# A change to a kernel

A Trainium2 kernel in raw Bass. Each change is traced through the code before it is run; then its result is given, and at the end why.

## The reference

~~~python
import numpy as np
import jax
import jax.numpy as jnp
def _softmax(x, axis=-1):
    return jax.nn.softmax(x, axis=axis)
def _gelu(x):
    return jax.nn.gelu(x, approximate=True)
def _silu(x):
    return jax.nn.silu(x)
def _sigmoid(x):
    return jax.nn.sigmoid(x)
def _layernorm(x, axis=-1, eps=1e-05):
    m = jnp.mean(x, axis=axis, keepdims=True)
    v = jnp.var(x, axis=axis, keepdims=True)
    return (x - m) / jnp.sqrt(v + eps)
def _scatter_add(tgt, idx, src, axis=0):
    return tgt.at[idx].add(src)
def _segment_sum(src, seg, n):
    return jax.ops.segment_sum(src, seg, n)
kernel_name = 'mk_adj_preln_d1_adj_r2_3937d6'
def setup_inputs(seed: int=0):
    np.random.seed(seed)
    _w = jnp.asarray
    def _rec_inputs():
        import jax
        import jax.numpy as jnp
        _gk = jax.random.key(seed)
        x = 7.22e-05 + 1 * jax.random.normal(jax.random.fold_in(_gk, 1), (8, 2048, 128), jnp.float32)
        _a = jax.random.bernoulli(jax.random.fold_in(_gk, 2), 0.000976562, (2048, 2048))
        _a = jnp.logical_or(_a, jnp.swapaxes(_a, -1, -2))
        _a = jnp.logical_or(_a, jnp.eye(2048, dtype=bool))
        _af = _a.astype(jnp.float32)
        _af = _af * jax.random.uniform(jax.random.fold_in(_gk, 3), (2048, 2048), jnp.float32, 0.05, 0.119748)
        adj = _af
        return (x, adj)
    x, adj = _rec_inputs()
    def _L0_gnn_setup():
        import jax, jax.numpy as jnp
        import numpy as np
        B, N, F_IN, F_OUT = (8, 2048, 128, 128)
        key = jax.random.key(seed)
        k1, k2, k3 = jax.random.split(key, 3)
        H = jax.random.normal(k1, (B, N, F_IN), dtype=jnp.float32)
        W = jax.random.normal(k2, (F_IN, F_OUT), dtype=jnp.float32) * (1.0 / np.sqrt(F_IN))
        A = jax.random.normal(k3, (N, N), dtype=jnp.float32) * (1.414 * np.sqrt(2.0 / (N + N)))
        return {'H': H, 'W': W, 'A': A}
    _L0_gnn_all = _L0_gnn_setup()
    _L0_gnn_in = {k: v for k, v in _L0_gnn_all.items() if k in ('W',)}
    del _L0_gnn_all
    return {'x': x, 'adj': adj, 'L0_gnn_W': _L0_gnn_in['W']}
def reference(x, adj, L0_gnn_W):
    import jax
    import jax.numpy as jnp
    def _L0_gnn_ref(H, W, A):
        import jax, jax.numpy as jnp
        import numpy as np
        B, N, F_IN, F_OUT = (8, 2048, 128, 128)
        HW = jnp.einsum('bnf,fo->bno', H, W)
        A_norm = jax.nn.relu((A + A.T) * 0.5)
        D = jnp.sum(A_norm, axis=1)
        D_safe = jnp.where(D > 0, D, 1.0)
        d_inv_sqrt = jnp.where(D > 0, D_safe ** (-0.5), 0.0)
        DAD = d_inv_sqrt[:, None] * A_norm * d_inv_sqrt[None, :]
        L_norm = jnp.eye(N, dtype=H.dtype) - DAD
        out = jnp.einsum('nm,bmo->bno', L_norm, HW)
        return jax.nn.relu(out)
    h = jnp.maximum(_layernorm(x, axis=-1), 0.0)
    x = x + _L0_gnn_ref(h, L0_gnn_W, adj)
    return x
_drawn_inputs = setup_inputs
def setup_inputs(seed=0):
    import zlib
    import numpy as np
    out = dict(_drawn_inputs(seed))
    spreads = {}
    factors = {}
    for name, (base, spread) in spreads.items():
        noise = np.random.default_rng([zlib.crc32(name.encode()), seed]).standard_normal(out[name].shape)
        drawn = base * np.exp(spread * noise) if base else spread * noise
        out[name] = jnp.asarray(drawn.astype(out[name].dtype))
    for name, factor in factors.items():
        out[name] = (out[name] * factor).astype(out[name].dtype)
    return out
~~~

## The kernel

This version passes the check below. Parts that the changes do not touch are left out, as marked.

~~~python
from contextlib import ExitStack
import concourse.bass as bass
from concourse import mybir
from concourse.alu_op_type import AluOpType as ALU
F32 = mybir.dt.float32
F16 = mybir.dt.float16
U32 = mybir.dt.uint32
ACT = mybir.ActivationFunctionType
AX_X = mybir.AxisListType.X
P = 128
GRP = 4
WIDE = GRP * P
EPS = 1e-5
H_SCALE = 2.0 ** 10
W_SCALE = 2.0 ** 10
G_SCALE = 2.0 ** -16
L_EXP = 11
DVE_MIRRORS = [(1, 3), (1, 3), (1, 3), (1, 3), (1, 3), (1, 3)]
LN_BATCH = 2
LN_SLOTS = 4
LN_OPS = 5
LN_RING = 3
STAT_AHEAD = 11
LN_STEP = 1
SPARES = 2
LEAD = 6
PAIR = 2
IDLE_TURNS = (6, 8)
W_AT = (7, 10)
ADD_AT = (9, 12)
STORE_AT = (11, 14)
FIRST_W_AT = (3, 6)
FORM_AT = (1, 3, 5)
FORM_HI = (2, 4, 6)
FORM_LO = (3, 5, 7)
FORM_OUT = (5, 7, 9)
CHAIN_HI = (3, 4, 5)
CHAIN_LO = (4, 5, 6)
PAIR_AT = (4, 5)
SUM_AT = (2, 5, 6)
W_PART_AT = ((4, 3), (6, 3), (7, 4), (8, 4))
ACCS = 6
SUMS = 3
POOL_UNITS = (4, 6)
EARLY_LO = {6: [4, 5]}
DSV_AT = (9, 12)
LATE_H = -0.5
H_EARLY = [-8, -7, -6, -6, -5, -5, LATE_H, LATE_H]
FORM_SLOTS = 4
PLAIN_ACCS = 4
def gnn_layer(nc, x, adj, w, out):
    B, N, F = x.shape
    T = N // P
    G = T // GRP
    QUARTERS = B // PAIR
    UNITS = T // PAIR
    HALF = T // 2
    PLAIN = QUARTERS * G // 2
    SLOTS = T * PLAIN
    PLAIN_TILES = PLAIN * PAIR
    TILES = 2 * PLAIN_TILES
    STEPS = T * G // 2
    PIECES = G * T
    T3_FROM = PIECES - HALF
    ORDER = [1, 2, 6, 3, 5, 7, 4]
    PARTS = QUARTERS * len(ORDER)
    assert (QUARTERS, F, w.shape[1]) == (4, P, P)
    RSTD_SCALE = H_SCALE * F ** 0.5
# ... lines 69 to 72 left out
    def by_dve(s, k):
        p = pairs.index(s)
        return sum(len(ks) for ks in DVE_MIRRORS[:p]) + DVE_MIRRORS[p].index(k) + 1
    def by_act(s, k):
        p = pairs.index(s)
        return sum(GRP - len(ks) for ks in DVE_MIRRORS[:p]) + [c for c in range(GRP) if c not in DVE_MIRRORS[p]].index(k) + 1
    mirrors_at = {s: [p for p in pairs if done[p] == s] for s in range(len(steps))}
    FRONT = len(steps)
    x_step = [0, 0, 0, 0, 1, 1, 2, 2]
    stat_slot = [-10, -10, -10, -10, -9, -9, -8, -8]
    h_slot = H_EARLY
    h_slot += [13, 15, 18, 20, 23, 25, 28, 31]
    h_slot += [T * 2 + 1 + 4 * k for k in range(UNITS)] + [T * 4 + 1 + 4 * k for k in range(UNITS)]
    stat_slot += [max(h_slot[UNITS + k - k % LN_BATCH] - STAT_AHEAD, 0) + k % LN_BATCH for k in range(3 * UNITS)]
    pair_slot = {stat_slot[u]: u // LN_BATCH for u in range(UNITS + LN_BATCH - 1, QUARTERS * UNITS, LN_BATCH)}
    form_slot = [33 + 10 * i for i in range(HALF)]
    first_pair_slot = [T * (PLAIN - 1) + 2, T * (PLAIN - 1) + 7]
    h_at, stat_at = {}, {}
    for u in range(QUARTERS * UNITS):
        h_at.setdefault(h_slot[u], []).append(u)
        stat_at.setdefault(stat_slot[u], []).append(u)
    assert [u for slot in sorted(h_at) for u in h_at[slot]] == list(range(QUARTERS * UNITS))
    assert [u for slot in sorted(stat_at) for u in stat_at[slot]] == list(range(QUARTERS * UNITS))
    def tile_of(e):
        if e < PLAIN_TILES:
            s, b = e // PAIR, e % PAIR
            return PAIR * (s // 2) + b, s % 2
        q, c = (e - PLAIN_TILES) // 4, (e - PLAIN_TILES) % 4
        b, j = [(0, 0), (0, 1), (1, 1), (1, 0)][c]
        return PAIR * q + b, 2 + j
# ... lines 103 to 106 left out
    t_forms = nc.dram_tensor("t_forms", (3, HALF, P, 2 * WIDE), F16, kind="Internal").ap()
    with ExitStack() as ctx:
        def sb(name, shape, dt=F32):
            return ctx.enter_context(nc.sbuf_tensor(name, shape, dt))
        def sem(name):
            return ctx.enter_context(nc.semaphore(name))
        S = sb("S", [P, T, N])
        L16 = S[:].bitcast(F16)
        hbuf = sb("hbuf", [P, QUARTERS * UNITS, 2, WIDE], F16)
# ... lines 116 to 138 left out
        ps = ctx.enter_context(nc.psum_tensor("ps", [P, 8, WIDE], F32))
        p1_v, w_u = (work[:, i, :] for i in (2, 3))
        pair_buf = work[:, 0:2, :]
        def summed(q, k):
            return ps[:, part_bank(q, k), :]
        T_BANK, XN_BANK = 4, 5
        def x_buf(u, b0=0, b1=GRP):
            home = hbuf[:, u + 2 * UNITS if u < 2 * UNITS else u].rearrange("p c w -> p (c w)").bitcast(F32)
            return home[:, b0 * P:b1 * P]
        def xn_buf(u, b0=0, b1=GRP):
            return x_buf(u, b0, b1) if u < UNITS else ps[:, XN_BANK, b0 * P:b1 * P]
        def piece_of(t):
            if t < STEPS:
                return t % T, t // T
            if t >= T3_FROM:
                return t - T3_FROM, 3
            i, r = (t - STEPS) // 3, (t - STEPS) % 3
            return [(i, 2), (i + HALF, 2), (i + HALF, 3)][r]
        def upper(t):
            mt, g = piece_of(t)
            return L16[:, mt, (2 * g + 1) * WIDE:(2 * g + 2) * WIDE]
        def l_hi(t):
            return spare[:, t, :] if t < SPARES else upper(t - SPARES)
        def l_lo(t):
            mt, g = piece_of(t)
            return L16[:, mt, 2 * g * WIDE:(2 * g + 1) * WIDE]
        def s_piece(t):
            mt, g = piece_of(t)
            return S[:, mt, g * WIDE:(g + 1) * WIDE]
        def chain_of(name, i):
            return T3_FROM + i if name == "T3" else STEPS + 3 * i + ["B11", "B21", "B22"].index(name)
        def back_lo(f, i):
            return l_lo([T, 0, T + HALF][f] + i)
        def back_hi(f, i):
            if f == 2 and i >= HALF - SPARES:
                return upper(HALF + i)
            return upper([T, 0, T + HALF][f] + i)
        def b_operand(k, i):
            if k in (4, 5, 6):
                f = {5: 0, 6: 1, 4: 2}[k]
                return back_hi(f, i), back_lo(f, i)
            t = chain_of({1: "B11", 2: "B21", 3: "B22", 7: "T3"}[k], i)
            return l_hi(t), l_lo(t)
# ... lines 182 to 193 left out
        def a_operand(q, k, i):
            if k in (1, 2, 4):
                at = {1: 0, 2: 2, 4: 3}[k] * P
                return [hbuf[:, q * UNITS + i, part, at:at + P] for part in range(2)]
            a, c = {7: (0, 0), 5: (0, 1), 3: (1, 0), 6: (1, 1)}[k]
            return [a_home(q, a, part, i // 2)[:, i % 2, c * P:(c + 1) * P] for part in range(2)]
# ... lines 200 to 259 left out
        rstd_ready = sem("rstd_ready")
        xn2_ready = sem("xn2_ready")
        sum_ready = sem("sum_ready")
        prod_scaled = sem("prod_scaled")
        def wait_x(eng, u):
            if u < 2 * UNITS:
                eng.wait_ge(x_in[u], 16 * PAIR)
            else:
                eng.wait_ge(x2_in[u % 4], 16 * PAIR * ((u - 2 * UNITS) // 4 + 1))
        def wait_xn(eng, u):
            if u < UNITS:
                eng.wait_ge(xn_ready, u + 1)
            else:
                eng.wait_ge(xn2_ready, u - UNITS + 1)
        def wait_h_lo(eng, count):
            first, last = POOL_UNITS
            if first < count <= last:
                eng.wait_ge(h_lo_pool, count - first)
            else:
                eng.wait_ge(h_lo_ready, count if count <= first else count - (last - first))
        def acc_bank(e):
            if e < PLAIN_TILES:
                return e % PLAIN_ACCS
            q, c = (e - PLAIN_TILES) // 4, (e - PLAIN_TILES) % 4
            return part_bank(q, [2, 3, 7, 4][c])
        def part_at(q, k):
            return len(ORDER) * q + ORDER.index(k)
        def part_bank(q, k):
            return part_at(q, k) % ACCS
        def wait_sum(eng, e):
            if e < PLAIN_TILES:
                eng.wait_ge(acc_done, e + 1)
            else:
                q, c = (e - PLAIN_TILES) // 4, (e - PLAIN_TILES) % 4
                eng.wait_ge([c11_ready, c12_ready, c22_ready, c21_ready][c], q + 1)
        def wait_spilled(eng):
            for s in t_out:
                eng.wait_ge(s, 16 * 3 * HALF // FORM_SLOTS)
        def pair_in(r):
            q, k = r // len(ORDER), r % len(ORDER)
            if k < 2:
                return q * (UNITS // 2) + 2 + k
            return (q + 1) * (UNITS // 2) + PAIR_AT.index(k) if k in PAIR_AT and q + 1 < QUARTERS else None
        def w_at(r, i):
            q, k = r // len(ORDER), r % len(ORDER)
            if r == 0 and i in FIRST_W_AT:
                return [PLAIN_TILES - 2 + FIRST_W_AT.index(i)]
            if r == PARTS - 1 and i == HALF - 1:
                return [TILES - 2]
            tiles = [PLAIN_TILES + 4 * q + W_PART_AT.index((k, i))] if (k, i) in W_PART_AT else []
            if q and (k + len(ORDER), i) in W_PART_AT:
                tiles.append(PLAIN_TILES + 4 * (q - 1) + W_PART_AT.index((k + len(ORDER), i)))
            return tiles
        def taken_in(r):
            q, k = r // len(ORDER), r % len(ORDER)
            e = PLAIN_TILES + 4 * q
            if r == 1:
                return [e - 2, e - 1]
            if r == PARTS - 1:
                return [e + 1]
            return [e] if k == 5 else [e - 3 + k] if q and k < 3 else []
        def dsv_slot(e):
            g = tile_of(e)[1]
            return g % 2, g + 1
        block = ctx.enter_context(nc.Block())
        @block.sync
        def _(sp):
            def load_x(u):
                done = x_in[u] if u < 2 * UNITS else x2_in[u % 4]
                for i in range(PAIR):
                    sp.dma_start(x_buf(u, PAIR * i, PAIR * (i + 1)).rearrange("p (b f) -> p b f", b=PAIR),
                                 x_v[u // UNITS, u % UNITS, i]).then_inc(done, 16)
            def load_sums(e):
                b, g = tile_of(e)
                sp.dma_start(sums[:, e % SUMS, :].rearrange("p (i f) -> p i f", i=GRP),
                             x_rows[b, g]).then_inc(sums_in[e % SUMS], 16)
            def store_sums(e):
                b, g = tile_of(e)
                sp.wait_ge(sum_ready, e + 1)
                sp.dma_start(out_rows[b, g],
                             sums[:, e % SUMS, :].rearrange("p (i f) -> p i f", i=GRP)).then_inc(out_done[e % SUMS], 16)
            def load_adj(i, j):
                whole = (i, j) != steps[-1]
                for k0, done in [(0, adj_in[i][j])] if whole else [(0, adj_in[i][j]), (GRP // 2, adj_half)]:
                    k1 = GRP if whole else k0 + GRP // 2
                    sp.dma_start(S[:, GRP * i + k0:GRP * i + k1, j * WIDE:(j + 1) * WIDE],
                                 adj_v[i][:, k0:k1, j * WIDE:(j + 1) * WIDE]).then_inc(done, 16)
            sp.dma_start(w_raw, w).then_inc(w_in, 16)
            for s, (i, j) in enumerate(steps):
                load_adj(i, j)
                if i < j:
                    load_adj(j, i)
                for u in range(UNITS):
                    if x_step[u] == s:
                        load_x(u)
            for u in range(UNITS, 2 * UNITS):
                load_x(u)
            for e in range(SUMS):
                load_sums(e)
            def reload_x(k):
                sp.wait_ge(h_hi_ready, k + 1)
                wait_h_lo(sp, k + 1)
                if k >= 4:
                    sp.wait_ge(x2_in[k % 4], 16 * PAIR * (k // 4))
                load_x(2 * UNITS + k)
            def spill_form(n):
                sp.wait_ge(t_hi_ready, n + 1)
                sp.wait_ge(t_lo_ready, n + 1)
                sp.dma_start(t_forms[n % 3, n // 3], form16[:, n % FORM_SLOTS, :]).then_inc(t_out[n % FORM_SLOTS], 16)
            def reload_form(f):
                wait_spilled(sp)
                mt, g = piece_of([T, 0, T + HALF][f])
                lo, hi = slice(2 * g * WIDE, (2 * g + 1) * WIDE), slice((2 * g + 1) * WIDE, (2 * g + 2) * WIDE)
                back = t_forms[f].rearrange("i p (h c) -> h p i c", h=2)
                own = HALF - SPARES if f == 2 else HALF
                sp.dma_start(L16[:, mt:mt + own, hi], back[0, :, 0:own]).then_inc(t_in[f], 16)
                if own < HALF:
                    sp.dma_start(L16[:, T - SPARES:T, WIDE:2 * WIDE], back[0, :, own:HALF]).then_inc(t_in[f], 16)
                sp.dma_start(L16[:, mt:mt + HALF, lo], back[1]).then_inc(t_in[f], 16)
            def result(e):
                store_sums(e)
                if e + SUMS < TILES:
                    sp.wait_ge(out_done[e % SUMS], 16 * (e // SUMS + 1))
                    load_sums(e + SUMS)
            for k in range(UNITS):
                reload_x(k)
            for tau in range(SLOTS):
# ... lines 387 to 391 left out
                for i in range(HALF):
                    for f in range(3):
                        if form_slot[i] + FORM_OUT[f] == tau:
                            spill_form(3 * i + f)
            sp.wait_ge(acc_done, PLAIN_TILES - PAIR)
            reload_form(1)
            sp.wait_ge(acc_done, PLAIN_TILES)
# ... lines 399 to 405 left out
        def _(pool):
            nc.gpsimd.memset(ident[:], 0.0).then_inc(ident_zero, 1)
            nc.gpsimd.memset(mhalf[:], -0.5).then_inc(ident_zero, 1)
            pool.wait_ge(ident_zero, 2)
            nc.gpsimd.affine_select(out=ident[:], in_=ident[:], compare_op=ALU.not_equal, fill=1.0, base=0,
                                    pattern=[[-1, P]], channel_multiplier=1).then_inc(ident_ready, 1)
            def normalise(first):
                k = first // LN_BATCH
                slot = first % LN_SLOTS
                neg_mean, v, y, t = (lnt[:, k % LN_RING, i, :] for i in range(4))
                mean_e, m2_e, mean_o, m2_o = (stats[:, slot:slot + LN_BATCH, :, i].rearrange("p u b -> p (u b)")
                                              for i in (1, 2, 4, 5))
                at = LN_OPS * k
                pool.wait_ge(stats_ready, first + LN_BATCH)
                if first >= UNITS + LN_RING * LN_BATCH:
                    pool.wait_ge(xn2_ready, first - (LN_RING - 1) * LN_BATCH - UNITS)
                nc.gpsimd.tensor_tensor(t, mean_e, mean_o, ALU.subtract).then_inc(ln_halves, 1)
                nc.gpsimd.tensor_tensor(neg_mean, mean_e, mean_o, ALU.add).then_inc(ln_halves, 1)
                nc.gpsimd.tensor_tensor(v, m2_e, m2_o, ALU.add).then_inc(ln_halves, 1)
                pool.wait_ge(ln_halves, 6 * k + 1)
                nc.gpsimd.tensor_tensor(t, t, t, ALU.mult).then_inc(ln_halves, 1)
                pool.wait_ge(ln_halves, 6 * k + 2)
                nc.gpsimd.tensor_scalar(neg_mean, neg_mean, -0.5, 0.0, ALU.mult, ALU.add).then_inc(ln_halves, 1)
                pool.wait_ge(ln_halves, 6 * k + 4)
                nc.gpsimd.tensor_scalar(t, t, 0.25 * F, EPS * F, ALU.mult, ALU.add).then_inc(ln_halves, 1)
                pool.wait_ge(ln_halves, 6 * k + 6)
                nc.gpsimd.tensor_tensor(v, v, t, ALU.add).then_inc(ln_v_ready, 1)
                pool.wait_ge(ln_v_ready, k + 1)
                nc.gpsimd.tensor_tensor(y, v, mhalf[:], ALU.pow).then_inc(ln_chain, 1)
                pool.wait_ge(ln_chain, at + 1)
                nc.gpsimd.tensor_tensor(t, v, y, ALU.mult).then_inc(ln_chain, 1)
                pool.wait_ge(ln_chain, at + 2)
                nc.gpsimd.tensor_tensor(t, t, y, ALU.mult).then_inc(ln_chain, 1)
                pool.wait_ge(ln_chain, at + 3)
                nc.gpsimd.tensor_scalar(t, t, -0.5 * RSTD_SCALE, 1.5 * RSTD_SCALE, ALU.mult, ALU.add).then_inc(ln_chain, 1)
                pool.wait_ge(ln_chain, at + 4)
                nc.gpsimd.tensor_tensor(y, y, t, ALU.mult).then_inc(ln_chain, 1)
                pool.wait_ge(ln_chain, at + 5)
                if first >= UNITS:
                    nc.gpsimd.tensor_tensor(neg_mean, neg_mean, y, ALU.mult).then_inc(rstd_ready, 1)
                    return
                for u in range(first, first + LN_BATCH):
                    for b in range(GRP):
                        c = (u - first) * GRP + b
                        last = nc.gpsimd.tensor_scalar(xn_buf(u, b, b + 1), x_buf(u, b, b + 1), neg_mean[:, c:c + 1],
                                                       y[:, c:c + 1], ALU.add, ALU.mult)
                    last.then_inc(xn_raw if POOL_UNITS[0] <= u < POOL_UNITS[1] else xn_ready, 1)
                    if not POOL_UNITS[0] <= u < POOL_UNITS[1]:
                        continue
                    pool.wait_ge(xn_raw, u - POOL_UNITS[0] + 1)
                    nc.gpsimd.tensor_scalar(xn_buf(u), xn_buf(u), 0.0, None, ALU.max).then_inc(xn_ready, 1)
            def scale_rows(g):
                if g >= 2:
                    pool.wait_ge(prod_taken, PLAIN_TILES - PAIR * (4 - g) + PAIR)
                nc.gpsimd.tensor_tensor(
                    dsv[:, g % 2, :].rearrange("p (i f) -> p i f", i=GRP),
                    svec[:].unsqueeze(1).to_broadcast([P, GRP, P]),
                    dpos[:, GRP * g:GRP * (g + 1)].unsqueeze(2).to_broadcast([P, GRP, P]),
                    ALU.mult).then_inc(dsv_ready, 1)
            def add_x(e):
                pool.wait_ge(prod_taken, e + 1)
                pool.wait_ge(sums_in[e % SUMS], 16 * (e // SUMS + 1))
                nc.gpsimd.tensor_tensor(sums[:, e % SUMS, :], res[:, e % 2, :], sums[:, e % SUMS, :],
                                        ALU.add).then_inc(sum_ready, 1)
            def split_h_lo(u):
                pool.wait_ge(h_hi_ready, u + 1)
                nc.gpsimd.tensor_tensor(hbuf[:, u, 1, :], xn_buf(u), hbuf[:, u, 0, :], ALU.subtract).then_inc(h_lo_pool, 1)
            for u in range(0, UNITS, LN_BATCH):
                normalise(u)
                for v in EARLY_LO.get(u, []):
                    split_h_lo(v)
            for tau in range(SLOTS):
                if tau in DSV_AT:
                    if tau == DSV_AT[0]:
                        pool.wait_ge(d_ready, 2)
                    scale_rows(DSV_AT.index(tau))
                if tau - LN_STEP in pair_slot:
# ... lines 483 to 491 left out
        def _(act):
            act.wait_ge(ident_ready, 1)
            nc.scalar.activation(gmax[:, 3:4], ident[:, 0:1], ACT.Sqrt)
            def relu_s(s, k):
                i, j = steps[s]
                n = GRP * j + k
                act.wait_ge(a_added, GRP * s + k + 1)
                piece = S[:, n, i * WIDE:(i + 1) * WIDE]
                nc.scalar.activation(piece, piece, ACT.Relu, accum_out=deg_part[:, n, i:i + 1]).then_inc(s_ready, 1)
            def take_mirror(s, k):
                i, j = steps[s]
                r = GRP * i + k
                act.wait_ge(m_turned, GRP * pairs.index(s) + k + 1)
                nc.scalar.activation(S[:, r, j * WIDE:(j + 1) * WIDE], ps[:, 4 + k, :], ACT.Copy,
                                     accum_out=deg_part[:, r, j:j + 1]).then_inc(m_taken_act, 1)
            def normalise(u):
                k = u // LN_BATCH
                neg_mean, y = (lnt[:, k % LN_RING, i, :] for i in (0, 2))
                act.wait_ge(rstd_ready, k - UNITS // LN_BATCH + 1)
                if u > UNITS:
                    wait_h_lo(act, u)
                for b in range(GRP):
                    c = u % LN_BATCH * GRP + b
                    last = nc.scalar.activation(xn_buf(u, b, b + 1), x_buf(u, b, b + 1), ACT.Relu,
                                                bias=neg_mean[:, c:c + 1], scale=y[:, c:c + 1])
                last.then_inc(xn2_ready, 1)
            def split_h_hi(u):
                wait_xn(act, u)
                nc.scalar.activation(hbuf[:, u, 0, :], xn_buf(u), ACT.Relu).then_inc(h_hi_ready, 1)
            def split_l_hi(t):
                if t >= SPARES:
                    act.wait_ge(l_lo_ready, t - SPARES + 1)
                mt, g = piece_of(t)
                if mt // GRP == g:
                    act.wait_ge(s_diag, mt + 1)
                if t >= T3_FROM:
                    act.wait_ge(t3_ready, t - T3_FROM + 1)
                    nc.scalar.activation(l_hi(t), s_piece(t), ACT.Copy).then_inc(l_hi_ready, 1)
                else:
                    nc.scalar.activation(l_hi(t), s_piece(t), ACT.Copy, scale=dneg[:, mt:mt + 1]).then_inc(l_hi_ready, 1)
            def scale_b12(i):
                b12 = s_piece(chain_of("T3", i))
                nc.scalar.activation(b12, b12, ACT.Copy, scale=dneg[:, i:i + 1]).then_inc(b12_ready, 1)
            def split_t_hi(n):
                act.wait_ge(t_ready, n + 1)
                if n >= FORM_SLOTS:
                    act.wait_ge(t_out[n % FORM_SLOTS], 16 * (n // FORM_SLOTS))
                nc.scalar.activation(form16[:, n % FORM_SLOTS, 0:WIDE], ps[:, T_BANK, :], ACT.Copy).then_inc(t_hi_ready, 1)
            def split_pair_hi(n):
                q, p = n // (UNITS // 2), n % (UNITS // 2)
                act.wait_ge(s_chain, 5 * (n + 1))
                if q:
                    act.wait_ge(part_done, part_at(q - 1, 3) + 1)
                else:
                    act.wait_ge(acc_done, PLAIN_TILES - PAIR)
                for a in range(2):
                    last = nc.scalar.activation(a_home(q, a, 0, p), pair_buf[:, :, 2 * a * P:2 * (a + 1) * P], ACT.Copy)
                last.then_inc(s_hi_ready, 1)
            def copy_p1(q):
                act.wait_ge(part_done, len(ORDER) * q + 1)
                if q:
                    act.wait_ge(c22_ready, q)
                else:
                    wait_spilled(act)
                nc.scalar.activation(p1_v, summed(q, 1), ACT.Copy).then_inc(p1_copied, 1)
            def split_g_hi(e):
                wait_sum(act, e)
                if e >= 2:
                    act.wait_ge(prod_done, e - 1)
                nc.scalar.activation(g16[:, e % 2, 0, :], ps[:, acc_bank(e), :], ACT.Copy,
                                     scale=G_SCALE).then_inc(g_hi_ready, 1)
            for s in range(len(steps)):
                for k in range(GRP):
                    relu_s(s, k)
                    for p in mirrors_at[s]:
                        if k not in DVE_MIRRORS[pairs.index(p)]:
                            take_mirror(p, k)
                for u in h_at.get(s - FRONT, []):
                    split_h_hi(u)
            act.wait_ge(deg_safe, 1)
            nc.scalar.activation(deg[:, 1, :], dsafe[:], ACT.Sqrt).then_inc(deg_root, 1)
            for u in h_at.get(LATE_H, []):
                split_h_hi(u)
            act.wait_ge(d_ready, 1)
            for t in range(LEAD):
                split_l_hi(t)
            for tau in range(SLOTS):
                s = tau // T
                if s and tau % T < PAIR:
                    split_g_hi(PAIR * (s - 1) + tau % T)
                if tau + LEAD < STEPS:
                    split_l_hi(tau + LEAD)
                for u in h_at.get(tau, []):
                    if u >= UNITS:
                        normalise(u)
                    split_h_hi(u)
                for i in range(HALF):
                    if form_slot[i] == tau:
                        scale_b12(i)
                    for f in range(3):
                        if form_slot[i] + FORM_HI[f] == tau:
# ... lines 593 to 617 left out
        def _(dve):
            def statistics(u):
                wait_x(dve, u)
                if u >= LN_SLOTS:
                    dve.wait_ge(ln_v_ready, (u - LN_SLOTS) // LN_BATCH + 1)
                for b in range(GRP):
                    last = nc.vector.bn_stats(stats[:, u % LN_SLOTS, b, :], x_buf(u, b, b + 1))
                last.then_inc(stats_ready, 1)
            def split_h_lo(u):
                dve.wait_ge(h_hi_ready, u + 1)
                nc.vector.scalar_tensor_tensor(hbuf[:, u, 1, :], xn_buf(u), 0.0, hbuf[:, u, 0, :], ALU.max,
                                               ALU.subtract).then_inc(h_lo_ready, 1)
            def add_transposed(s, k):
                i, j = steps[s]
                dve.wait_ge(a_turned, GRP * s + (k + 1 if i < j else GRP))
                piece = S[:, GRP * j + k, i * WIDE:(i + 1) * WIDE]
                nc.vector.tensor_tensor(piece, ps[:, k, :], piece, ALU.add).then_inc(a_added, 1)
            def take_mirror(s, k):
                i, j = steps[s]
                r = GRP * i + k
                dve.wait_ge(m_turned, GRP * pairs.index(s) + k + 1)
                nc.vector.tensor_scalar(S[:, r, j * WIDE:(j + 1) * WIDE], ps[:, 4 + k, :], 0.0, None, ALU.max, ALU.add,
                                        accum_out=deg_part[:, r, j:j + 1]).then_inc(m_taken_dve, 1)
            def take_diag(mt):
                d = S[:, mt, mt * P:(mt + 1) * P]
                nc.vector.scalar_tensor_tensor(d, ident[:], dminus[:, mt:mt + 1], d, ALU.mult, ALU.add).then_inc(s_diag, 1)
            def split_l_lo(t):
                dve.wait_ge(l_hi_ready, t + 1)
                if t >= T3_FROM:
                    nc.vector.tensor_tensor(l_lo(t), s_piece(t), l_hi(t), ALU.subtract).then_inc(l_lo_ready, 1)
                else:
                    mt = piece_of(t)[0]
                    nc.vector.scalar_tensor_tensor(l_lo(t), s_piece(t), dneg[:, mt:mt + 1], l_hi(t), ALU.mult,
                                                   ALU.subtract).then_inc(l_lo_ready, 1)
# ... lines 652 to 664 left out
            def third_form(i):
                mt = i + HALF
                dve.wait_ge(t_ready, 3 * i + 1)
                b12 = s_piece(chain_of("T3", i))
                nc.vector.scalar_tensor_tensor(b12, s_piece(chain_of("B22", i)), dneg[:, mt:mt + 1], b12, ALU.mult,
                                               ALU.subtract).then_inc(t3_ready, 1)
            def split_t_lo(n):
                dve.wait_ge(t_hi_ready, n + 1)
                nc.vector.tensor_tensor(form16[:, n % FORM_SLOTS, WIDE:2 * WIDE], ps[:, T_BANK, :],
                                        form16[:, n % FORM_SLOTS, 0:WIDE], ALU.subtract).then_inc(t_lo_ready, 1)
            def combine_pair(n):
                q, p = n // (UNITS // 2), n % (UNITS // 2)
                u = q * UNITS + 2 * p
                wait_h_lo(dve, UNITS * QUARTERS)
                if n:
                    dve.wait_ge(s_lo_ready, n)
                else:
                    wait_spilled(dve)
                nc.vector.tensor_tensor(pair_buf, hbuf[:, u:u + 2, 0, :], hbuf[:, u:u + 2, 1, :], ALU.add).then_inc(s_chain, 1)
                a11, a21, a12, a22 = (pair_buf[:, :, i * P:(i + 1) * P] for i in range(4))
                s3, s1, s4, s2 = a11, a21, a12, a22
# ... lines 686 to 693 left out
            def split_pair_lo(n):
                q, p = n // (UNITS // 2), n % (UNITS // 2)
                dve.wait_ge(s_hi_ready, n + 1)
                for a in range(2):
                    last = nc.vector.tensor_tensor(a_home(q, a, 1, p), pair_buf[:, :, 2 * a * P:2 * (a + 1) * P],
                                                   a_home(q, a, 0, p), ALU.subtract)
                last.then_inc(s_lo_ready, 1)
            def sum_c11(q):
                dve.wait_ge(p1_copied, q + 1)
                dve.wait_ge(part_done, part_at(q, 2) + 1)
                nc.vector.tensor_tensor(summed(q, 2), summed(q, 2), p1_v, ALU.add).then_inc(c11_ready, 1)
            def sum_w(q):
                dve.wait_ge(part_done, part_at(q, 6) + 1)
                if q:
                    dve.wait_ge(c21_ready, q)
                nc.vector.tensor_tensor(w_u, summed(q, 6), p1_v, ALU.add).then_inc(w_ready, 1)
            def sum_c12(q):
                dve.wait_ge(part_done, part_at(q, 5) + 1)
                dve.wait_ge(w_ready, q + 1)
                nc.vector.tensor_tensor(p1_v, summed(q, 5), w_u, ALU.add).then_inc(v_ready, 1)
                dve.wait_ge(v_ready, q + 1)
                nc.vector.tensor_tensor(summed(q, 3), summed(q, 3), p1_v, ALU.add).then_inc(c12_ready, 1)
            def sum_c22(q):
                dve.wait_ge(part_done, part_at(q, 7) + 1)
                nc.vector.tensor_tensor(w_u, summed(q, 7), w_u, ALU.add).then_inc(u_ready, 1)
                dve.wait_ge(u_ready, q + 1)
                nc.vector.tensor_tensor(summed(q, 7), summed(q, 7), p1_v, ALU.add).then_inc(c22_ready, 1)
            def sum_c21(q):
                dve.wait_ge(part_done, len(ORDER) * (q + 1))
                dve.wait_ge(u_ready, q + 1)
                nc.vector.tensor_tensor(summed(q, 4), summed(q, 4), w_u, ALU.add).then_inc(c21_ready, 1)
            def split_g_lo(e):
                dve.wait_ge(g_hi_ready, e + 1)
                nc.vector.scalar_tensor_tensor(g16[:, e % 2, 1, :], ps[:, acc_bank(e), :], G_SCALE, g16[:, e % 2, 0, :],
                                               ALU.mult, ALU.subtract).then_inc(g_lo_ready, 1)
            def take_product(e):
                dve.wait_ge(prod_done, e + 1)
                slot, count = dsv_slot(e)
                dve.wait_ge(dsv_ready, count)
                if e >= 2:
                    dve.wait_ge(sum_ready, e - 1)
                nc.vector.scalar_tensor_tensor(res[:, e % 2, :], ps[:, 6 + e % 2, :], 0.0, dsv[:, slot, :],
                                               ALU.max, ALU.mult).then_inc(prod_taken, 1)
            def finish_product(e):
                dve.wait_ge(prod_done, e + 1)
                slot, count = dsv_slot(e)
                dve.wait_ge(dsv_ready, count)
                dve.wait_ge(sum_ready, e)
                dve.wait_ge(sums_in[e % SUMS], 16 * (e // SUMS + 1))
                prod = ps[:, 6 + e % 2, :]
                nc.vector.tensor_tensor(prod, prod, dsv[:, slot, :], ALU.mult).then_inc(prod_scaled, 1)
                dve.wait_ge(prod_scaled, e - PLAIN_TILES + 1)
                nc.vector.scalar_tensor_tensor(sums[:, e % SUMS, :], prod, 0.0, sums[:, e % SUMS, :], ALU.max,
                                               ALU.add).then_inc(sum_ready, 1)
# ... lines 748 to 750 left out
            dve.wait_ge(w_summed, 1)
            nc.vector.tensor_scalar(w_sum, ps[:, 6, 0:P], 1e-30, None, ALU.max).then_inc(w_chain, 1)
            dve.wait_ge(w_chain, 3)
            nc.vector.tensor_scalar(w_sum.bitcast(U32), w_sum.bitcast(U32), 0x7F800000, None,
# ... lines 755 to 791 left out
            dve.wait_ge(max_turned, 1)
            nc.vector.reduce_max(top, ps[:, 4, 0:P], AX_X).then_inc(deg_chain, 1)
            dve.wait_ge(deg_chain, 4)
            nc.vector.tensor_tensor(t, t, y, ALU.mult).then_inc(deg_chain, 1)
# ... lines 796 to 806 left out
            nc.vector.tensor_scalar(dpos[:], y, unscale, 2.0 ** (64 - L_EXP), ALU.mult, ALU.mult).then_inc(d_ready, 1)
            dve.wait_ge(d_ready, 1)
            for tau in range(SLOTS):
                s = tau // T
                if tau == 0:
                    for t in range(LEAD):
                        if t == 4:
                            split_h_lo(6)
                            split_h_lo(7)
                        take_diag(t + 1)
                        split_l_lo(t)
                    nc.vector.tensor_scalar(npos[:], dneg[:], -1.0, None, ALU.mult).then_inc(d_ready, 1)
                if s and tau % T < PAIR:
                    split_g_lo(PAIR * (s - 1) + tau % T)
                if tau + LEAD < STEPS:
# ... lines 822 to 831 left out
                for i in range(HALF):
# ... lines 833 to 835 left out
                    for f in range(3):
                        if form_slot[i] + FORM_AT[f] == tau:
                            if i == 0 and f == 0:
                                dve.wait_ge(d_ready, 3)
                            if f == 0:
                                take_diag(HALF + i)
                                dve.wait_ge(s_diag, HALF + i + 1)
                            form_t(3 * i + f)
                            if f == 0:
# ... lines 845 to 888 left out
        def _(pe):
            pe.wait_ge(w_chain, 2)
            nc.tensor.matmul(ps[:, 6, 0:P], ones, w_abs, start=True, stop=True).then_inc(w_summed, 1)
            pe.wait_ge(ident_ready, 1)
            def turn_adj(s, k):
                i, j = steps[s]
                n = GRP * j + k
                if s:
                    pe.wait_ge(a_added, GRP * (s - 1) + k + 1)
                for q in range(GRP):
                    last = nc.tensor.transpose(ps[:, k, q * P:(q + 1) * P], S[:, GRP * i + q, n * P:(n + 1) * P], ident[:])
                last.then_inc(a_turned, 1)
            def turn_last(s):
                i, j = steps[s]
                for q in range(GRP):
                    if q == GRP // 2:
                        pe.wait_ge(adj_half, 16)
                    for k in range(GRP):
# ... lines 907 to 910 left out
                        if q == GRP - 1:
                            last.then_inc(a_turned, 1)
            def turn_mirror(s, k):
                i, j = steps[s]
                r, p = GRP * i + k, pairs.index(s)
                if p:
                    if k in DVE_MIRRORS[p - 1]:
                        pe.wait_ge(m_taken_dve, by_dve(pairs[p - 1], k))
                    else:
                        pe.wait_ge(m_taken_act, by_act(pairs[p - 1], k))
                for q in range(GRP):
                    last = nc.tensor.transpose(ps[:, 4 + k, q * P:(q + 1) * P], S[:, GRP * j + q, r * P:(r + 1) * P], ident[:])
                last.then_inc(m_turned, 1)
            for s, (i, j) in enumerate(steps):
                pe.wait_ge(adj_in[i][j], 16)
# ... lines 926 to 936 left out
            def keep_busy(bank, turns):
                for i in range(turns):
                    nc.tensor.matmul(ps[:, bank, :], hbuf[:, 0, 0, 0:P], hbuf[:, 0, 0, :], start=True, stop=True)
            pe.wait_ge(m_taken_dve, sum(len(ks) for ks in DVE_MIRRORS))
            pe.wait_ge(h_hi_ready, 1)
            keep_busy(7, IDLE_TURNS[0])
            pe.wait_ge(max_ready, 1)
            nc.tensor.transpose(ps[:, 4, 0:P], gmax[:, 0:1].to_broadcast([P, P]), ident[:]).then_inc(max_turned, 1)
            keep_busy(7, IDLE_TURNS[1])
            def products(s, mt):
                q, g = s // 2, s % 2
                u, t = q * UNITS + mt % UNITS, g * T + mt
                if s < 2:
                    pe.wait_ge(l_hi_ready, t + 1)
                if s % 2 == 0 and mt < UNITS:
                    wait_h_lo(pe, u + 1)
                for b in range(PAIR):
                    e = PAIR * s + b
                    if mt == 0 and e >= PLAIN_ACCS:
                        pe.wait_ge(g_lo_ready, e - PLAIN_ACCS + 1)
                    acc, at = ps[:, acc_bank(e), :], (mt // UNITS * PAIR + b) * P
                    nc.tensor.matmul(acc, hbuf[:, u, 0, at:at + P], l_hi(t), start=(mt == 0), stop=False)
                    nc.tensor.matmul(acc, hbuf[:, u, 1, at:at + P], l_hi(t), start=False, stop=False)
                if s < 2:
                    pe.wait_ge(l_lo_ready, t + 1)
                for b in range(PAIR):
                    acc, at = ps[:, acc_bank(PAIR * s + b), :], (mt // UNITS * PAIR + b) * P
                    last = nc.tensor.matmul(acc, hbuf[:, u, 0, at:at + P], l_lo(t), start=False, stop=(mt == T - 1))
                    if mt == T - 1:
                        last.then_inc(acc_done, 1)
            def part(q, k, i):
                starts, ends = i == 0, i == HALF - 1
                a_hi, a_lo = a_operand(q, k, i)
                b_hi, b_lo = b_operand(k, i)
                acc = ps[:, part_bank(q, k), :]
                nc.tensor.matmul(acc, a_hi, b_hi, start=starts, stop=False)
                nc.tensor.matmul(acc, a_hi, b_lo, start=False, stop=False)
                last = nc.tensor.matmul(acc, a_lo, b_hi, start=False, stop=ends)
                if ends:
                    last.then_inc(part_done, 1)
            def wait_part(q, k):
                r = part_at(q, k)
                if r < PLAIN_ACCS:
                    pe.wait_ge(g_lo_ready, PLAIN_TILES - PLAIN_ACCS + r + 1)
                elif r == T_BANK:
                    pe.wait_ge(t_lo_ready, 3 * HALF)
                elif r == XN_BANK:
                    wait_h_lo(pe, UNITS * QUARTERS)
                else:
                    q0, k0 = (r - ACCS) // len(ORDER), ORDER[(r - ACCS) % len(ORDER)]
                    if k0 in (1, 6, 5):
                        pe.wait_ge({1: p1_copied, 6: w_ready, 5: v_ready}[k0], q0 + 1)
                    else:
                        pe.wait_ge(g_lo_ready, PLAIN_TILES + 4 * q0 + [2, 3, 7, 4].index(k0) + 1)
                if q == 0 and k in (4, 5, 6):
                    f = {5: 0, 6: 1, 4: 2}[k]
                    pe.wait_ge(t_in[f], 48 if f == 2 else 32)
                if q == 0 and k == 1:
                    pe.wait_ge(l_lo_ready, T3_FROM)
            def multiply_w(e):
                pe.wait_ge(g_lo_ready, e + 1)
                if e == 0:
                    pe.wait_ge(w_chain, 8)
                if e >= 2:
                    pe.wait_ge(prod_taken if e - 2 < PLAIN_TILES else sum_ready, e - 1)
                for i in range(GRP):
                    acc, cols = ps[:, 6 + e % 2, i * P:(i + 1) * P], slice(i * P, (i + 1) * P)
                    nc.tensor.matmul(acc, g16[:, e % 2, 0, cols], w16[:, 0, :], start=True, stop=False)
                    nc.tensor.matmul(acc, g16[:, e % 2, 0, cols], w16[:, 1, :], start=False, stop=False)
                    last = nc.tensor.matmul(acc, g16[:, e % 2, 1, cols], w16[:, 0, :], start=False, stop=True)
                last.then_inc(prod_done, 1)
            for s in range(PLAIN):
                for mt in range(T):
                    products(s, mt)
                    if s and mt in W_AT:
                        multiply_w(PAIR * (s - 1) + W_AT.index(mt))
            for r in range(PARTS):
                q, k = r // len(ORDER), r % len(ORDER)
                wait_part(q, ORDER[k])
                for i in range(HALF):
                    if ORDER[k] in (3, 5, 6, 7) and i % 2 == 0:
                        pe.wait_ge(s_lo_ready, UNITS // 2 * q + i // 2 + 1)
# ... lines 1019 to 1024 left out
_INS = ["x", "adj", "L0_gnn_W"]
def kernel(**inputs):
# ... lines 1027 to 1032 left out
    for name in _INS:
        a = _np.ascontiguousarray(inputs[name])
        arrays[f"in_{name}_dram"] = a
        args.append(nc.dram_tensor(f"in_{name}_dram", a.shape, _mybir.dt.from_np(a.dtype), kind="ExternalInput").ap())
    x = arrays["in_x_dram"]
    out = nc.dram_tensor("out_0_dram", x.shape, _mybir.dt.from_np(x.dtype), kind="ExternalOutput").ap()
# ... lines 1039 to 1042 left out
~~~

## The check

Each version is built for the chip and then run in the instruction-level simulator with its race detector on. The run must end, and the outputs must be finite and agree with the reference within bounds. A version can fail by a data race, a semaphore race, a deadlock, NaN or inf, wrong values, a read of memory that it has not written, or a refusal by the build. The simulator fills memory that was never written with NaN and refuses most reads of bytes that still belong to an earlier tile. The race detector takes semaphore waits and drains, with what follows from them, as order. Queue order serves between TensorE's matmuls and transposes, except in the row-tile case below; on another engine it does not order a compute instruction's write after an earlier compute instruction's read, whatever the distance. It also counts as data races, when nothing orders them, two engines on one PSUM bank and 32-partition quadrant, reads included; two matmuls from different row tiles of one tiling mode into one bank and quadrant; and two Pool instructions in which different Q7 cores both read or both write the same 16 partitions, the cores being counted from each operand's start partition. A wait on an engine's compute instruction covers its earlier compute instructions. Most reads of SBUF or PSUM bytes last written under another tensor's name are refused, padding included.

## Change 1, to the kernel above

~~~diff
--- before.py
+++ after.py
@@ -42,10 +42,11 @@
 ACCS = 6
 SUMS = 3
 POOL_UNITS = (4, 6)
+EARLY = 6
+LATE_H = (8, 10)
 EARLY_LO = {6: [4, 5]}
 DSV_AT = (9, 12)
-LATE_H = -0.5
-H_EARLY = [-8, -7, -6, -6, -5, -5, LATE_H, LATE_H]
+H_EARLY = [-8, -7, -6, -6, -5, -5]
 FORM_SLOTS = 4
 PLAIN_ACCS = 4
 def gnn_layer(nc, x, adj, w, out):
@@ -78,13 +79,13 @@
         return sum(GRP - len(ks) for ks in DVE_MIRRORS[:p]) + [c for c in range(GRP) if c not in DVE_MIRRORS[p]].index(k) + 1
     mirrors_at = {s: [p for p in pairs if done[p] == s] for s in range(len(steps))}
     FRONT = len(steps)
-    x_step = [0, 0, 0, 0, 1, 1, 2, 2]
-    stat_slot = [-10, -10, -10, -10, -9, -9, -8, -8]
-    h_slot = H_EARLY
+    x_step = [0, 0, 0, 0, 1, 1]
+    stat_slot = [-10, -10, -10, -10, -9, -9, 0, 1]
+    h_slot = H_EARLY + list(LATE_H)
     h_slot += [13, 15, 18, 20, 23, 25, 28, 31]
     h_slot += [T * 2 + 1 + 4 * k for k in range(UNITS)] + [T * 4 + 1 + 4 * k for k in range(UNITS)]
     stat_slot += [max(h_slot[UNITS + k - k % LN_BATCH] - STAT_AHEAD, 0) + k % LN_BATCH for k in range(3 * UNITS)]
-    pair_slot = {stat_slot[u]: u // LN_BATCH for u in range(UNITS + LN_BATCH - 1, QUARTERS * UNITS, LN_BATCH)}
+    pair_slot = {stat_slot[u]: u // LN_BATCH for u in range(EARLY + LN_BATCH - 1, QUARTERS * UNITS, LN_BATCH)}
     form_slot = [33 + 10 * i for i in range(HALF)]
     first_pair_slot = [T * (PLAIN - 1) + 2, T * (PLAIN - 1) + 7]
     h_at, stat_at = {}, {}
@@ -146,10 +147,11 @@
             home = hbuf[:, u + 2 * UNITS if u < 2 * UNITS else u].rearrange("p c w -> p (c w)").bitcast(F32)
             return home[:, b0 * P:b1 * P]
         def xn_buf(u, b0=0, b1=GRP):
-            return x_buf(u, b0, b1) if u < UNITS else ps[:, XN_BANK, b0 * P:b1 * P]
+            return x_buf(u, b0, b1) if u < EARLY else ps[:, XN_BANK, b0 * P:b1 * P]
+        row_tiles = list(range(EARLY)) + list(range(UNITS, UNITS + EARLY)) + [m for m in range(T) if m % UNITS >= EARLY]
         def piece_of(t):
             if t < STEPS:
-                return t % T, t // T
+                return row_tiles[t % T], t // T
             if t >= T3_FROM:
                 return t - T3_FROM, 3
             i, r = (t - STEPS) // 3, (t - STEPS) % 3
@@ -167,12 +169,15 @@
             return S[:, mt, g * WIDE:(g + 1) * WIDE]
         def chain_of(name, i):
             return T3_FROM + i if name == "T3" else STEPS + 3 * i + ["B11", "B21", "B22"].index(name)
+        back_at = [(0, 1), (0, 0), (HALF, 1)]
         def back_lo(f, i):
-            return l_lo([T, 0, T + HALF][f] + i)
+            mt, g = back_at[f]
+            return L16[:, mt + i, 2 * g * WIDE:(2 * g + 1) * WIDE]
         def back_hi(f, i):
+            mt, g = back_at[f]
             if f == 2 and i >= HALF - SPARES:
-                return upper(HALF + i)
-            return upper([T, 0, T + HALF][f] + i)
+                g = 0
+            return L16[:, mt + i, (2 * g + 1) * WIDE:(2 * g + 2) * WIDE]
         def b_operand(k, i):
             if k in (4, 5, 6):
                 f = {5: 0, 6: 1, 4: 2}[k]
@@ -267,10 +272,10 @@
             else:
                 eng.wait_ge(x2_in[u % 4], 16 * PAIR * ((u - 2 * UNITS) // 4 + 1))
         def wait_xn(eng, u):
-            if u < UNITS:
+            if u < EARLY:
                 eng.wait_ge(xn_ready, u + 1)
             else:
-                eng.wait_ge(xn2_ready, u - UNITS + 1)
+                eng.wait_ge(xn2_ready, u - EARLY + 1)
         def wait_h_lo(eng, count):
             first, last = POOL_UNITS
             if first < count <= last:
@@ -349,10 +354,10 @@
                 load_adj(i, j)
                 if i < j:
                     load_adj(j, i)
-                for u in range(UNITS):
+                for u in range(EARLY):
                     if x_step[u] == s:
                         load_x(u)
-            for u in range(UNITS, 2 * UNITS):
+            for u in range(EARLY, 2 * UNITS):
                 load_x(u)
             for e in range(SUMS):
                 load_sums(e)
@@ -368,7 +373,7 @@
                 sp.dma_start(t_forms[n % 3, n // 3], form16[:, n % FORM_SLOTS, :]).then_inc(t_out[n % FORM_SLOTS], 16)
             def reload_form(f):
                 wait_spilled(sp)
-                mt, g = piece_of([T, 0, T + HALF][f])
+                mt, g = back_at[f]
                 lo, hi = slice(2 * g * WIDE, (2 * g + 1) * WIDE), slice((2 * g + 1) * WIDE, (2 * g + 2) * WIDE)
                 back = t_forms[f].rearrange("i p (h c) -> h p i c", h=2)
                 own = HALF - SPARES if f == 2 else HALF
@@ -417,8 +422,8 @@
                                               for i in (1, 2, 4, 5))
                 at = LN_OPS * k
                 pool.wait_ge(stats_ready, first + LN_BATCH)
-                if first >= UNITS + LN_RING * LN_BATCH:
-                    pool.wait_ge(xn2_ready, first - (LN_RING - 1) * LN_BATCH - UNITS)
+                if first >= EARLY + LN_RING * LN_BATCH:
+                    pool.wait_ge(xn2_ready, first - (LN_RING - 1) * LN_BATCH - EARLY)
                 nc.gpsimd.tensor_tensor(t, mean_e, mean_o, ALU.subtract).then_inc(ln_halves, 1)
                 nc.gpsimd.tensor_tensor(neg_mean, mean_e, mean_o, ALU.add).then_inc(ln_halves, 1)
                 nc.gpsimd.tensor_tensor(v, m2_e, m2_o, ALU.add).then_inc(ln_halves, 1)
@@ -441,7 +446,7 @@
                 pool.wait_ge(ln_chain, at + 4)
                 nc.gpsimd.tensor_tensor(y, y, t, ALU.mult).then_inc(ln_chain, 1)
                 pool.wait_ge(ln_chain, at + 5)
-                if first >= UNITS:
+                if first >= EARLY:
                     nc.gpsimd.tensor_tensor(neg_mean, neg_mean, y, ALU.mult).then_inc(rstd_ready, 1)
                     return
                 for u in range(first, first + LN_BATCH):
@@ -470,7 +475,7 @@
             def split_h_lo(u):
                 pool.wait_ge(h_hi_ready, u + 1)
                 nc.gpsimd.tensor_tensor(hbuf[:, u, 1, :], xn_buf(u), hbuf[:, u, 0, :], ALU.subtract).then_inc(h_lo_pool, 1)
-            for u in range(0, UNITS, LN_BATCH):
+            for u in range(0, EARLY, LN_BATCH):
                 normalise(u)
                 for v in EARLY_LO.get(u, []):
                     split_h_lo(v)
@@ -507,8 +512,8 @@
             def normalise(u):
                 k = u // LN_BATCH
                 neg_mean, y = (lnt[:, k % LN_RING, i, :] for i in (0, 2))
-                act.wait_ge(rstd_ready, k - UNITS // LN_BATCH + 1)
-                if u > UNITS:
+                act.wait_ge(rstd_ready, k - EARLY // LN_BATCH + 1)
+                if u > EARLY:
                     wait_h_lo(act, u)
                 for b in range(GRP):
                     c = u % LN_BATCH * GRP + b
@@ -570,8 +575,6 @@
                     split_h_hi(u)
             act.wait_ge(deg_safe, 1)
             nc.scalar.activation(deg[:, 1, :], dsafe[:], ACT.Sqrt).then_inc(deg_root, 1)
-            for u in h_at.get(LATE_H, []):
-                split_h_hi(u)
             act.wait_ge(d_ready, 1)
             for t in range(LEAD):
                 split_l_hi(t)
@@ -582,8 +585,7 @@
                 if tau + LEAD < STEPS:
                     split_l_hi(tau + LEAD)
                 for u in h_at.get(tau, []):
-                    if u >= UNITS:
-                        normalise(u)
+                    normalise(u)
                     split_h_hi(u)
                 for i in range(HALF):
                     if form_slot[i] == tau:
@@ -943,26 +945,27 @@
             pe.wait_ge(max_ready, 1)
             nc.tensor.transpose(ps[:, 4, 0:P], gmax[:, 0:1].to_broadcast([P, P]), ident[:]).then_inc(max_turned, 1)
             keep_busy(7, IDLE_TURNS[1])
-            def products(s, mt):
+            def products(s, i):
                 q, g = s // 2, s % 2
-                u, t = q * UNITS + mt % UNITS, g * T + mt
+                mt, t = row_tiles[i], g * T + i
+                u = q * UNITS + mt % UNITS
                 if s < 2:
                     pe.wait_ge(l_hi_ready, t + 1)
                 if s % 2 == 0 and mt < UNITS:
                     wait_h_lo(pe, u + 1)
                 for b in range(PAIR):
                     e = PAIR * s + b
-                    if mt == 0 and e >= PLAIN_ACCS:
+                    if i == 0 and e >= PLAIN_ACCS:
                         pe.wait_ge(g_lo_ready, e - PLAIN_ACCS + 1)
                     acc, at = ps[:, acc_bank(e), :], (mt // UNITS * PAIR + b) * P
-                    nc.tensor.matmul(acc, hbuf[:, u, 0, at:at + P], l_hi(t), start=(mt == 0), stop=False)
+                    nc.tensor.matmul(acc, hbuf[:, u, 0, at:at + P], l_hi(t), start=(i == 0), stop=False)
                     nc.tensor.matmul(acc, hbuf[:, u, 1, at:at + P], l_hi(t), start=False, stop=False)
                 if s < 2:
                     pe.wait_ge(l_lo_ready, t + 1)
                 for b in range(PAIR):
                     acc, at = ps[:, acc_bank(PAIR * s + b), :], (mt // UNITS * PAIR + b) * P
-                    last = nc.tensor.matmul(acc, hbuf[:, u, 0, at:at + P], l_lo(t), start=False, stop=(mt == T - 1))
-                    if mt == T - 1:
+                    last = nc.tensor.matmul(acc, hbuf[:, u, 0, at:at + P], l_lo(t), start=False, stop=(i == T - 1))
+                    if i == T - 1:
                         last.then_inc(acc_done, 1)
             def part(q, k, i):
                 starts, ends = i == 0, i == HALF - 1
@@ -1006,10 +1009,10 @@
                     last = nc.tensor.matmul(acc, g16[:, e % 2, 1, cols], w16[:, 0, :], start=False, stop=True)
                 last.then_inc(prod_done, 1)
             for s in range(PLAIN):
-                for mt in range(T):
-                    products(s, mt)
-                    if s and mt in W_AT:
-                        multiply_w(PAIR * (s - 1) + W_AT.index(mt))
+                for i in range(T):
+                    products(s, i)
+                    if s and i in W_AT:
+                        multiply_w(PAIR * (s - 1) + W_AT.index(i))
             for r in range(PARTS):
                 q, k = r // len(ORDER), r % len(ORDER)
                 wait_part(q, ORDER[k])
~~~

### Trace

1. The diff, hunk by hunk.
 - Constants: `EARLY = 6` and `LATE_H = (8, 10)` are added; `H_EARLY` drops its last two entries.
 - Schedules: `x_step` has six entries; `stat_slot` puts units 6 and 7 at slots 0 and 1; `h_slot` puts them at 8 and 10; `pair_slot` starts at u = 7.
 - `xn_buf`: units 6 and 7 move to PSUM bank 5. `row_tiles` reorders the plain pieces in `piece_of`.
 - `back_at` replaces the `piece_of` lookups in `back_lo`, `back_hi` and `reload_form`.
 - `wait_xn`: `xn2_ready` is counted from unit 6.
 - SP: x loads for units 6 and 7 move after the adj loads.
 - Pool `normalise`: thresholds go from UNITS to EARLY; the opening loop covers units 0 to 5.
 - ACT: `normalise` is counted from EARLY; the `LATE_H` block before `d_ready` is removed; `normalise(u)` is called for every unit in the tau loop.
 - PE: `products` walks `row_tiles`, with start and stop on the index i.
 - No hunk lies in the DVE program.

2. Sizes: T = 16, UNITS = HALF = 8, PLAIN = 8, SLOTS = 128, STEPS = 32. The printed `h_slot` is sorted: -8, -7, -6, -6, -5, -5, 8, 10, 13, 15 and on. `stat_slot` is -10 four times, -9 twice, 0, 1, then u = 8: 13 - 11 = 2, u = 9: 3, u = 10: 7, u = 11: 8. Both asserts hold on the order of units. `pair_slot` gets {1: 3, 3: 4, 8: 5, ...}, with no collision among these.

3. Does the reordering break the pieces? `row_tiles` = 0..5, 8..13, 6, 7, 14, 15, all sixteen rows once. `l_hi(t)` for t >= 2 is the upper half of piece t - 2, and `split_l_hi` waits `l_lo_ready` at t - 1, after the subtraction that read piece t - 2. That dependency is by index t, so it follows the permutation. At t = 4, g = 0 and mt = 4, so no diagonal wait is needed; at t = 20, mt = 4 and g = 1, and `s_diag` 5 is asked. Closed by `act.wait_ge(l_lo_ready, t - SPARES + 1)`.

4. Does `back_at` name the old places? Previously piece T was (0, 1), piece 0 was (0, 0) and piece T + HALF was (8, 1); `back_at` has those three. For f = 2 and i = 6 or 7 the old `upper(14)` and `upper(15)` were rows 14 and 15 in group 0; now g = 0 with mt + i = 14, 15. The same bytes, and `reload_form` targets `T - SPARES:T` at columns `WIDE:2 * WIDE`, which agrees.

5. PSUM accumulation in `products`: the first matmul into a bank now has start at i = 0 (row 0), and stop with `acc_done` at i = 15. The Trainium skill on PSUM says the first matmul of a group clears the written bits of the bank and quadrants; one group per bank is open here (banks 0 to 3, by `e % 4`), so the flags remain consistent.

6. The removed ACT block held `split_h_hi(6)` and `split_h_hi(7)` ahead of `act.wait_ge(d_ready, 1)`. Those two increments of `h_hi_ready`, the 7th and 8th, now come at tau = 8 and tau = 10 in the ACT loop. Who asks for values 7 and 8 earlier? The DVE program, unchanged, has inside `if tau == 0:` the lines `for t in range(LEAD):` `if t == 4:` `split_h_lo(6)` `split_h_lo(7)`. `split_h_lo(6)` starts with `dve.wait_ge(h_hi_ready, u + 1)`, that is 7.

7. Can 7 be reached while DVE stands there? DVE has run, for t = 0 to 3, `take_diag(1..4)` and `split_l_lo(0..3)`, so `l_lo_ready` = 4. `split_l_lo(4)` comes after the two h splits in the same iteration, so it is not issued.
 ACT before its loop: `split_l_hi` for t = 0..5. The largest demand is t = 5: `l_lo_ready` >= 4, met.
 ACT tau = 0: `tau + LEAD` = 6 < 32, so `split_l_hi(6)` waits `l_lo_ready` >= 6 - 2 + 1 = 5. That needs `split_l_lo(4)`.
 So ACT stands at tau = 0 and never arrives at tau = 8, where the seventh `h_hi_ready` increment is. `h_hi_ready` has six increments from slots -8 to -5 and stays at 6. DVE wants 7, ACT wants `l_lo_ready` 5, each behind the other on its in-order queue.

8. Is there another source for either semaphore? `h_hi_ready` is incremented in the printed `split_h_hi` on ACT alone; `l_lo_ready` in the printed `split_l_lo` on DVE alone. Some ACT and DVE lines are left out, but they are untouched by the change. The tau = 0 block and the ACT line with `split_l_hi(tau + LEAD)` are both printed, and `split_l_hi` precedes the `h_at` loop in each slot. The cycle does not depend on an unseen line.

9. A second ring lies behind it: `normalise(6)` on ACT waits `rstd_ready` 1, which Pool gives after `stats_ready` reaches 8. `stat_slot` puts statistics of unit 6 at slot 0; the DVE line that reads `stat_at` there is left out, so its place relative to the tau = 0 block is not judged. The cycle in step 7 suffices alone.

10. Does another fault strike earlier? SP loads units 6 and 7 into `hbuf[:, 22]` and `hbuf[:, 23]`, free then; their reload asks `h_hi_ready` 7 and stands too. PE reaches i = 4 and waits `l_lo_ready` 5. The first use of bank 5 for unit 6 is after tau = 8 and is never made. `reload_x(0..5)` keeps its waits on `h_hi_ready` and `wait_h_lo`. Nothing printed before the stall loses an order, and no new operand form appears before it.

11. Weighing: the layout and index changes in steps 3 to 5 hold, but the DVE call pair left at t == 4 asks for products of a later ACT slot. The cycle is certain on every schedule, so the forecast is a stop with ACT, DVE, PE and SP waiting.

Verdict before the run: it deadlocks (chance of passing: 3 in 100).

### Result

The version deadlocked.

~~~text
DeadlockException: Deadlock detected!
simulate(): machine quiescent with 50 timeline(s) still parked — deadlock:
  core 0 I-1019: parked on SemWait { wait: SyncWait { sync_type: semaphore, id: 171, ant_name: Some("l_lo_ready"), wait_mode: sem_ge_imm, wait_value: Some(5), wait_reg: None }, receive_overhead_ns: 8 }
  core 0 I-123: parked on SemWait { wait: SyncWait { sync_type: semaphore, id: 167, ant_name: Some("h_lo_pool"), wait_mode: sem_ge_imm, wait_value: Some(1), wait_reg: None }, receive_overhead_ns: 0 }
  core 0 I-1815: parked on SemWait { wait: SyncWait { sync_type: semaphore, id: 166, ant_name: Some("h_hi_ready"), wait_mode: sem_ge_imm, wait_value: Some(7), wait_reg: None }, receive_overhead_ns: 7 }
[cut]
~~~

## Trying a fix

Step 7 explains `h_hi_ready` 7 and `l_lo_ready` 5. The wait for `h_lo_pool` 1 is a second slip, missed by step 10. `wait_h_lo` asks that value for count 5, in `reload_x(4)` on SP and in `products` on PE; the cut message does not show whose I-123 is. Only Pool's `split_h_lo` raises it, and `EARLY_LO` runs units 4 and 5 after `normalise(6)`. With `range(0, EARLY, LN_BATCH)` the opening loop visits 0, 2 and 4, so key 6 is never read. Those splits must follow `normalise(4)`. DVE must also drop its early splits of 6 and 7; the left-out part of its slot loop likely splits whatever `h_at` names, so another printed call would count each twice.

~~~diff
--- before.py
+++ after.py
@@ -45,5 +45,5 @@
 EARLY = 6
 LATE_H = (8, 10)
-EARLY_LO = {6: [4, 5]}
+EARLY_LO = {4: [4, 5]}
 DSV_AT = (9, 12)
 H_EARLY = [-8, -7, -6, -6, -5, -5]
@@ -813,7 +813,4 @@
                 if tau == 0:
                     for t in range(LEAD):
-                        if t == 4:
-                            split_h_lo(6)
-                            split_h_lo(7)
                         take_diag(t + 1)
                         split_l_lo(t)
~~~

DVE can now issue `split_l_lo(4)`, and Pool raises `h_lo_pool` twice once ACT has split units 4 and 5 at step 5. Units 6 and 7 keep slots 8 and 10, after statistics at 0 and 1. The risk is the left-out DVE loop: if it skips units below UNITS, `h_lo_ready` falls two short and another deadlock follows. ACT handles these units from the same `h_at`, which makes the general form likelier. Chance of passing: 83 in 100.

The patched version passed the check.

The pass bears out both causes together; no run tested either hunk alone, and the patched version was not run on a chip. It also bears out the guess that left-out DVE lines split units 6 and 7; in which DVE slots they do so is not shown. The patch cures both faults and keeps the late slots; it gives up the place of Pool's splits behind `normalise(6)`, which the change itself moved into the slot loop.

## Why change 1 failed

A wait needs an increment that does not itself depend on getting past that wait. Before the change, the `LATE_H` block on ACT stood before `d_ready` and supplied DVE's early splits; Pool's opening loop reached 6, so the key in `EARLY_LO` was looked up.

The second fault has its own rule: work held in a table runs only if the loop still visits its key.

The Trainium skill's page on debugging hangs names unsatisfiable semaphore waits as a cause, so a chip would hang too (not run).

The trace in hindsight. The forecast of a deadlock was right, and step 7 decided it.

The trace missed the second fault, though step 1 noted that the opening loop covers units 0 to 5. Step 10 is false twice. "PE reaches i = 4 and waits `l_lo_ready` 5": `products(0, 4)` first calls `wait_h_lo(pe, 5)` and stops there. "their reload asks `h_hi_ready` 7 and stands too": SP already stops in `reload_x(4)`, before it comes to units 6 and 7.

Step 9 left its ring unjudged, since it rests on a left-out line. If that line takes unit 7's statistics at DVE's `tau` = 1, they lie behind the stalled `split_h_lo(6)`, and the ring closes through the same call. The patched version keeps that schedule but drops the call, so its pass does not show the ring open in the failing version.

To carry over. When a change shortens a loop or moves work to a later slot, look up every table keyed by that loop's index and every consumer on the other engines that still waits for the old count or place.
